# A change to a kernel

A Trainium2 kernel in raw Bass. Each change is traced through the code before it is run; then its result is given, and at the end why.

## The inputs

From the reference program:

~~~python
kernel_name = 'mk_flamingo_gated_d4_seqx_r4_a2a067'
~~~

The reference program's inputs, by name, type and shape:

~~~text
x: float32 [16, 128, 256]
ctx_1024: float32 [16, 128, 256]
fside_Bx1xSxS2_0: float32 [16, 1, 128, 128]
mask_BxSxS2_bk0: bool [16, 128, 128]
mask_BxS2_bk0: bool [16, 128]
g_xattn: float32 [4]
g_ffn: float32 [4]
L0_xattn_Wq: float32 [256, 256]
L0_xattn_bq: float32 [256]
L0_xattn_Wk: float32 [256, 256]
L0_xattn_bk: float32 [256]
L0_xattn_Wv: float32 [256, 256]
L0_xattn_bv: float32 [256]
L0_xattn_Wo: float32 [256, 256]
L0_xattn_bo: float32 [256]
L0_ffn_router_w: float32 [8, 256]
L0_ffn_gate_w: float32 [8, 704, 256]
L0_ffn_up_w: float32 [8, 704, 256]
L0_ffn_down_w: float32 [8, 256, 704]
L1_xattn_Wq: float32 [256, 256]
L1_xattn_bq: float32 [256]
L1_xattn_Wk: float32 [256, 256]
L1_xattn_bk: float32 [256]
L1_xattn_Wv: float32 [256, 256]
L1_xattn_bv: float32 [256]
L1_xattn_Wout: float32 [256, 256]
L1_xattn_bout: float32 [256]
L1_ffn_gate_w: float32 [8, 256]
L1_ffn_gate_bias: float32 [8]
L1_ffn_w1: float32 [8, 512, 256]
L1_ffn_w2: float32 [8, 256, 512]
L1_ffn_w3: float32 [8, 512, 256]
L1_ffn_sw1: float32 [512, 256]
L1_ffn_sw2: float32 [256, 512]
L1_ffn_sw3: float32 [512, 256]
L2_xattn_Wq: float32 [256, 256]
L2_xattn_bq: float32 [256]
L2_xattn_Wk: float32 [256, 256]
L2_xattn_bk: float32 [256]
L2_xattn_Wv: float32 [256, 256]
L2_xattn_bv: float32 [256]
L2_xattn_Wo: float32 [256, 256]
L2_xattn_bo: float32 [256]
L2_ffn_phi_w: float32 [2048, 256]
L2_ffn_phi_b: float32 [2048]
L2_ffn_expert_w: float32 [64, 256, 256]
L2_ffn_expert_b: float32 [64, 256]
L3_xattn_W_Q: float32 [256, 1024]
L3_xattn_W_K: float32 [256, 1024]
L3_xattn_W_V: float32 [256, 1024]
L3_xattn_W_O: float32 [1024, 256]
L3_ffn_Wq: float32 [256, 512]
L3_ffn_bq: float32 [512]
L3_ffn_bn_gamma: float32 [64]
L3_ffn_bn_beta: float32 [64]
L3_ffn_sub_key0: float32 [32, 32]
L3_ffn_sub_key1: float32 [32, 32]
L3_ffn_expert_down: float32 [256, 256]
L3_ffn_expert_up: float32 [256, 256]
~~~

## The kernel

This version passes the check below. Parts that the changes do not touch are left out, as marked.

~~~python
import numpy as np
import concourse.bass as bass
from concourse import mybir
F32, BF16, I32, U8 = mybir.dt.float32, mybir.dt.bfloat16, mybir.dt.int32, mybir.dt.uint8
ALU, ACT, AX = mybir.AluOpType, mybir.ActivationFunctionType, mybir.AxisListType
BYTES = {F32: 4, BF16: 2, I32: 4, U8: 1}
P = 128
B, S, D = 16, 128, 256
T = B * S
KD = D // P
HEADS = 16
EPS = 1e-5
SBUF_END = 229344
BIG = 2.0 ** 100
# ... lines 15 to 21 left out
QH, QD, NKEY, TOPK = 8, 64, 32, 4
class Signal:
    def __init__(self, semaphore, unit, start):
        self.semaphore, self.unit, self.start, self.value = semaphore, unit, start, start
    def up(self):
        self.value += self.unit
        return self.semaphore, self.unit
    def at(self, n):
        return self.semaphore, self.start + n * self.unit
    def now(self):
        return self.semaphore, self.value
class Core:
    def __init__(self, nc, d, out):
        self.nc, self.d, self.out = nc, d, out
        self.signals, self.retired, self.names = {}, [], 0
        self.floor, self.limit, self.at = nc.sbuf_base // 32 * 32 + 32, SBUF_END, 0
        self.ahead = {}
        self.banks = [nc.alloc_psum_tensor(f"bank{i}", [P, 512], F32).ap() for i in range(8)]
        self.freed = [None] * 8
        self.turns, self.turn_bank = 0, {}
        self.x = self.sb("x_residual", [P, B, D])
        self.xn = self.sb("x_normed", [P, B, D])
        self.xnT = self.sb("x_normed_T", [P, KD, T])
        self.ctxT = self.sb("context_T", [P, KD, T])
        self.ident = self.sb("identity", [P, P])
        self.ones = self.sb("ones", [P, P])
        self.before = self.sb("strictly_before", [P, P])
        self.neg_ident = self.sb("minus_identity", [P, P], BF16)
# ... lines 50 to 55 stand in the diff
        self.meanvar = self.sb("ln_mean_var", [P, B, 2])
        self.vareps = self.sb("ln_var_eps", [P, B])
        self.rstd = self.sb("ln_rstd", [P, B])
        self.vstep = self.named("vector_step")
        self.astep = self.named("scalar_step")
        self.gstep = self.named("gpsimd_step")
        self.consts = self.named("constants_set")
        self.gates_loaded = self.named("gates_loaded", 16)
        self.gates_set = self.named("gates_set")
        self.x_loaded = [self.named(f"x_loaded{i}", 16) for i in range(8)]
        self.ctx_loaded = [self.named(f"context_loaded{i}", 16) for i in range(4)]
        self.ln_var = self.named("ln_variance")
        self.ln_rstd = self.named("ln_rstd")
        self.xn_ready = self.named("x_normed")
        self.xn_turned = self.named("x_normed_turned")
        self.xnT_ready = self.named("x_normed_T")
        self.x_gated = self.named("x_with_output_bias")
# ... lines 73 to 84 left out
    def sb(self, name, shape, dtype=F32):
        ap, self.floor = self.place(name, shape, dtype, self.floor)
        return ap
# ... lines 88 to 90 left out
    def tmp(self, name, shape, dtype=F32):
        ap, self.at = self.place(name, shape, dtype, self.at)
# ... lines 93 to 95 left out
        return self.nc.dram_tensor(name, shape, dtype, kind="Internal").ap()
    def take(self, *banks):
        for event in {self.freed[i] for i in banks if self.freed[i]}:
            self.nc.tensor.wait_ge(*event)
        for i in banks:
            self.freed[i] = None
    def turn(self, key):
        i = self.turn_bank[key] = 6 + self.turns % 2
        self.turns += 1
        self.take(i)
        return i
    def transpose(self, out, in_):
        return self.nc.tensor.transpose(out, in_, self.ident)
    def ln_stats(self, b):
        v = self.nc.vector
        v.bn_stats(self.stats[:, b, :], self.x[:, b, :]).then_inc(*self.vstep.up())
        v.wait_ge(*self.vstep.now())
        v.bn_aggr(self.meanvar[:, b, :], self.stats[:, b, :]).then_inc(*self.ln_var.up())
    def ln_power(self, s, b):
        g = self.nc.gpsimd
        g.wait_ge(*self.ln_var.at(s * B + b + 1))
        g.tensor_scalar(self.vareps[:, b:b + 1], self.meanvar[:, b, 1:2], EPS, None, ALU.add).then_inc(*self.gstep.up())
        g.wait_ge(*self.gstep.now())
        g.tensor_tensor(self.rstd[:, b:b + 1], self.vareps[:, b:b + 1], self.half_power[:, 0:1],
                        ALU.pow).then_inc(*self.ln_rstd.up())
    def ln_apply(self, s, b):
        v = self.nc.vector
        v.wait_ge(*self.ln_rstd.at(s * B + b + 1))
        v.tensor_scalar(self.xn[:, b, :], self.x[:, b, :], self.meanvar[:, b, 0:1], self.rstd[:, b:b + 1],
                        ALU.subtract, ALU.mult).then_inc(*self.xn_ready.up())
    def ln_turn(self, s, b):
        t = self.nc.tensor
        i = self.turn(("ln", s, b))
        t.wait_ge(*self.xn_ready.at(s * B + b + 1))
        self.transpose(self.banks[i][:, 0:P], self.xn[:, b, 0:P])
        self.transpose(self.banks[i][:, P:2 * P], self.xn[:, b, P:2 * P]).then_inc(*self.xn_turned.up())
        self.freed[i] = self.xnT_ready.at(s * B + b + 1)
    def ln_keep(self, s, b):
        a = self.nc.scalar
        bank = self.banks[self.turn_bank["ln", s, b]]
        a.wait_ge(*self.xn_turned.at(s * B + b + 1))
        a.activation(self.xnT[:, :, b * P:(b + 1) * P], bank[:, 0:KD * P].rearrange("p (k t) -> p k t", k=KD),
                     ACT.Copy).then_inc(*self.xnT_ready.up())
    def update(self, b, y, gate):
        self.nc.vector.scalar_tensor_tensor(
            self.x[:, b, :], y, self.gates[:, gate:gate + 1], self.x[:, b, :], ALU.mult, ALU.add).then_inc(*self.vstep.up())
class Begin:
    s = 0
    def __init__(self, c):
        self.c = c
    def pool(self):
        c, g = self.c, self.c.nc.gpsimd
        for m, value in ((c.ident, 0.0), (c.identb, 0.0), (c.neg_ident, 0.0), (c.ones, 1.0), (c.onesb, 1.0),
                         (c.half_power, -0.5)):
            g.memset(m, value).then_inc(*c.consts.up())
        g.wait_ge(*c.consts.at(6))
        for m, value in ((c.ident, 1.0), (c.identb, 1.0), (c.neg_ident, -1.0)):
            g.affine_select(out=m, in_=m, compare_op=ALU.not_equal, fill=value, base=0,
                            pattern=[[-1, P]], channel_multiplier=1).then_inc(*c.consts.up())
        g.affine_select(out=c.before, in_=c.ones, compare_op=ALU.is_gt, fill=0.0, base=0,
                        pattern=[[1, P]], channel_multiplier=-1).then_inc(*c.consts.up())
    def dve(self):
        c, v = self.c, self.c.nc.vector
        v.wait_ge(*c.consts.at(10))
# ... lines 160 to 165 stand in the diff
    def act(self):
# ... lines 167 to 173 stand in the diff
    def sp(self):
        c, q = self.c, self.c.nc.sync
        q.dma_start(c.gates[:, 0:4], c.d["g_xattn"].to_broadcast([P, 4])).then_inc(*c.gates_loaded.up())
        q.dma_start(c.gates[:, 4:8], c.d["g_ffn"].to_broadcast([P, 4])).then_inc(*c.gates_loaded.up())
        self.load_x(0)
        self.load_x(2)
    def sp_rest(self):
        c, q = self.c, self.c.nc.sync
        for g in range(4):
            cols = slice(g * 4 * P, (g + 1) * 4 * P)
            q.dma_start(c.ctxT[:, :, cols], c.d["ctxT"][:, :, cols]).then_inc(*c.ctx_loaded[g].up())
            if g < 3:
                self.load_x(4 * g + 4)
                self.load_x(4 * g + 6)
    def tail_dve(self, k):
        c = self.c
        if k < B:
            if k % 2 == 0:
                c.nc.vector.wait_ge(*c.x_loaded[k // 2].at(1))
            c.ln_stats(k)
        if 2 <= k < B + 2:
            c.ln_apply(0, k - 2)
    def tail_pool(self, k):
        if k < B:
            self.c.ln_power(0, k)
    def tail_pe(self, k):
        if 2 <= k < B + 2:
            self.c.ln_turn(0, k - 2)
    def tail_act(self, k):
        if 2 <= k < B + 2:
            self.c.ln_keep(0, k - 2)
    def attention_may_begin(self, engine):
        pass
    def all_taken(self, engine):
        pass
class Attention:
    def __init__(self, c, layer, dk, group, scale, mask, tail, ahead):
        self.c, self.layer, self.dk, self.group, self.scale, self.mask = c, layer, dk, group, scale, mask
        self.tail, self.ahead = tail, ahead
        self.s = 2 * layer
        small = self.small = dk == 16
        self.bias = small
# ... lines 216 to 218 left out
        tok = self.tok = group * P
        c.at = c.floor
        t = c.tmp
        self.wq, self.wk, self.wv = t("wq", [P, KD, width]), t("wk", [P, KD, width]), t("wv", [P, KD, width])
        self.wo = t("wo", [P, tiles, D])
# ... lines 224 to 230 left out
            self.kT = [t("kT", [P, tiles, tok]) for _ in range(2)]
# ... lines 232 to 234 left out
        self.probs = [t("probsT", [P, 4, P]) for _ in range(4)]
        self.maxes = [t("row_max", [P, 2, 4], BF16) for _ in range(2)]
        self.recips = [t("recips", [P, HEADS]) for _ in range(2)]
        self.o_row = [t("attn_out", [P, HEADS, dk]) for _ in range(2)]
        self.o_col = [t("attn_outT", [P, tiles, P]) for _ in range(2)]
        if self.bias:
            self.bq, self.bk = t("bq", [P, tiles]), t("bk", [P, tiles])
# ... lines 242 to 254 left out
        sig = c.named
        self.weights_loaded = sig("attention_weights", 16)
        self.projected = sig("projected")
# ... lines 258 to 261 left out
        self.v_kept = sig("values")
        self.ones_set = sig("values_ones")
        self.scored, self.maxed = sig("scores_for_max"), sig("row_maxima")
        self.shifted, self.exped = sig("scores_less_max"), sig("probabilities")
        self.weighed, self.o_kept = sig("values_weighed"), sig("attention_normed")
        self.o_turned, self.o_col_kept = sig("attention_turned"), sig("attention_T")
        self.o_projected = sig("attention_projected")
        self.gbo_set = sig("gated_output_bias")
# ... lines 270 to 276 left out
    def projections(self, g):
        keys, queries = ([(g, kind, m) for m in range(self.tiles)] for kind in "kq")
        values = [(g, "v", (bi, h)) for bi in range(self.group) for h in range((self.width + 511) // 512)]
        if g:
            return keys + queries + values
        return keys + values + queries if self.layer else queries + keys + values
    def order_projections(self):
        groups, units = B // self.group, 2 * B
        self.first = self.projections(0)
        early = [x for x in self.projections(1) if x[1] != "q"] if self.small else []
        self.early = early
        self.behind = {u: [] for u in range(units + 9)}
        todo = []
        for u in range(units):
            b, pair = u // 2, u % 2
            if b % self.group == 0 and pair == 0:
                if b // self.group + 1 < groups:
                    todo = [x for x in self.projections(b // self.group + 1) if x not in early]
# ... lines 295 to 297 left out
        order = self.first + early + [x for u in range(units) for x in self.behind[u]]
        self.place_of = {x: i for i, x in enumerate(order)}
# ... lines 300 to 302 left out
    def operands(self, h, b, exact):
        g, bi = b // self.group, b % self.group
# ... lines 305 to 311 left out
    def pe_project(self, x):
        c, t, (g, kind, m) = self.c, self.c.nc.tensor, x
        tok, i = self.tok, self.c.turn((self.layer, x))
        bank = c.banks[i]
        if kind == "v":
            bi, half = m
            b = g * self.group + bi
            cols = min(self.width, 512)
# ... lines 320 to 327 left out
        src, w = (c.ctxT, self.wk) if kind == "k" else (c.xnT, self.wq)
# ... lines 329 to 340 left out
    def pe_scores_for_max(self, u):
# ... lines 342 to 349 left out
                t.wait_ge(*self.qb_kept.at(max(self.narrow_of[g, x, self.tiles - 1] for x in "qk") + 1))
# ... lines 351 to 367 left out
        c.freed[0] = c.freed[1] = self.maxed.at(u + 1)
    def pe_scores_for_exp(self, u, products):
# ... lines 370 to 389 left out
        c.freed[2] = c.freed[3] = self.exped.at(u + 1)
    def pe_times_v(self, u):
        c, t = self.c, self.c.nc.tensor
        b, pair = u // 2, u % 2
        g, bi = b // self.group, b % self.group
# ... lines 395 to 442 left out
        c.freed[i] = c.ln_var.at((self.s + 1) * B + b + 1)
    def pe(self):
        c, units = self.c, 2 * B
# ... lines 446 to 475 left out
        c, a, (g, kind, m) = self.c, self.c.nc.scalar, x
        bank = c.banks[c.turn_bank[self.layer, x]]
        tok, dst = self.tok, g % 2
# ... lines 479 to 520 left out
    def act_exp(self, u):
        c, a = self.c, self.c.nc.scalar
        a.wait_ge(*self.shifted.at(u + 1))
        if u >= 2:
            a.wait_ge(*self.weighed_at(u - 2))
        for j in range(2):
            a.activation(self.probs[2 * (u % 2) + j].rearrange("p h q -> p (h q)"), c.banks[2 + j],
                         ACT.Exp, scale=self.scale).then_inc(*(self.exped if j else c.astep).up())
    def act(self):
        c, units = self.c, 2 * B
# ... lines 531 to 553 left out
    def dve_project(self, x):
        c, v, (g, kind, m) = self.c, self.c.nc.vector, x
        bank = c.banks[c.turn_bank[self.layer, x]]
        tok, dst = self.tok, g % 2
        if kind == "v":
            if not self.bias:
                return
            bi = m[0]
# ... lines 562 to 572 left out
        y, part = self.raw[n % 2], self.parts[n // 2 % 2]
# ... lines 574 to 581 left out
    def dve_max(self, u):
        c, v = self.c, self.c.nc.vector
        v.wait_ge(*self.scored.at(u + 1))
        if u >= 2:
            v.wait_ge(*self.shifted.at(u - 1))
        for j in range(2):
            v.tensor_reduce(self.maxes[u % 2][:, j, :], c.banks[j].rearrange("p (h k) -> p h k", h=4),
                            AX.X, ALU.max).then_inc(*(self.maxed if j else c.vstep).up())
    def dve_normalize(self, b, r):
# ... lines 591 to 607 left out
    def dve_out(self, b):
        c, v = self.c, self.c.nc.vector
        i = c.turn_bank[self.layer, "out", b]
        v.wait_ge(*self.o_projected.at(b + 1))
        if self.bias:
            v.wait_ge(*c.x_gated.at(self.layer * B + b + 1))
        c.update(b, c.banks[i][:, 0:D], self.layer)
        v.wait_ge(*c.vstep.now())
        c.ln_stats(b)
    def dve(self):
        c, v, units = self.c, self.c.nc.vector, 2 * B
# ... lines 619 to 666 left out
    def pool_pair(self, b):
# ... lines 668 to 671 left out
        for n, dst in enumerate((self.r_q[i], self.r_k[i])):
# ... lines 673 to 680 left out
    def pool(self):
        c, g, units = self.c, self.c.nc.gpsimd, 2 * B
# ... lines 683 to 707 left out
    def sp_pair(self, b):
        c, q, i = self.c, self.c.nc.sync, b % 2
        if b >= 2:
            q.wait_ge(*self.pair_biased.at(b - 1))
            q.wait_ge(*self.any_set.at(b - 1))
        for n, (rel, keep) in enumerate((("rel", "keep"), ("relT", "keepT"))):
            q.dma_start(self.rel[i][n], c.d[rel][b]).then_inc(*self.pair_loaded[i].up())
            q.dma_start(self.keep[i][n], c.d[keep][b]).then_inc(*self.pair_loaded[i].up())
    def sp_store_parts(self, x):
        q, (g, kind, m) = self.c.nc.sync, x
        q.wait_ge(*self.lo_kept.at(self.narrow_of[x] + 1))
        if g >= 2:
            q.wait_ge(*self.stack_loaded[kind][g % 2].at(TERMS * (g // 2)))
        q.dma_start(self.parts_dram[kind][g % 2].rearrange("s (m p) c -> p s m c", p=P),
                    self.parts[self.narrow_of[x] // 2 % 2]).then_inc(*self.parts_stored[kind][g % 2].up())
    def sp_load_stack(self, kind, g):
        q, dk, i = self.c.nc.sync, self.dk, g % 2
        q.wait_ge(*self.parts_stored[kind][i].at(g // 2 + 1))
        if g >= 2:
            q.wait_ge(*self.weighed_at(2 * (g - 1) * self.group - 1))
        for s, which in enumerate(QPARTS if kind == "q" else KPARTS):
            q.dma_start(self.stack[kind][i][s * dk:(s + 1) * dk, :, :],
                        self.parts_dram[kind][i][which].rearrange("(d h) c -> d h c", d=dk)).then_inc(*self.stack_loaded[kind][i].up())
    def sp(self):
        c, q, d, units = self.c, self.c.nc.sync, self.c.d, 2 * B
        pre = f"L{self.layer}_"
# ... lines 734 to 738 left out
        for dst, src in loads:
            q.dma_start(dst, src).then_inc(*self.weights_loaded.up())
# ... lines 741 to 747 left out
        last = self.tiles - 1
# ... lines 749 to 759 left out
            self.sp_load_stack("k", 1)
        for u in range(units):
            if u == self.ahead_unit():
                self.tail.all_taken(q)
                self.ahead.ahead_sp()
            if self.mask == "pairs" and u % 2 == 1 and u // 2 + 3 < B:
                self.sp_pair(u // 2 + 3)
            if self.small:
                for x in self.behind[u - 1] if u else ():
                    if x[1] != "v" and x[2] == last:
                        self.sp_load_stack(x[1], x[0])
# ... lines 771 to 776 stand in the diff
        self.s = 2 * layer + 1
        self.shared = layer == 1
        self.gate = 4 + layer
        self.blocks = T * topk // P + experts - 1
        self.chunks = -(-inter // P)
        self.last_rows = inter - (self.chunks - 1) * P
        self.wide = KD * 2 * inter + self.chunks * D
        self.groups, n = [], 0
        while n < self.chunks:
            k = 2 if n + 2 < self.chunks or (n + 2 == self.chunks and self.last_rows == P) else 1
            self.groups.append(list(range(n, n + k)))
# ... lines 788 to 790 left out
        c.limit = SBUF_END - 512
# ... lines 792 to 796 left out
    def ahead_dve(self):
        if self.layer == 0:
            self.c.bias_parts.dve()
    def ahead_sp(self):
# ... lines 801 to 803 left out
        q.dma_start(self.router, c.d[f"L{self.layer}_router"]).then_inc(*self.router_loaded.up())
        if self.shared:
            q.dma_start(self.bias8, c.d["L1_gate_bias"].to_broadcast([P, 8])).then_inc(*self.router_loaded.up())
            q.dma_start(self.shared_w, c.d["L1_shared"]).then_inc(*self.shared_loaded.up())
    def begin(self, front):
        c, topk, blocks, sig = self.c, self.topk, self.blocks, self.c.named
        self.front = front
        c.at = c.floor
        c.limit = SBUF_END
# ... lines 813 to 815 left out
        self.attention_limit, c.limit = c.limit, min(c.limit, self.ahead_limit)
# ... lines 817 to 819 left out
        self.cols = [t("block_T", [P, KD, P]) for _ in range(2)]
# ... lines 821 to 825 left out
        self.zeros = t("zeros", [P, 2 * D])
# ... lines 827 to 852 left out
        c.limit = self.attention_limit
# ... lines 854 to 860 left out
        c.freed[o] = self.cols_kept.at(i + 1)
    def pe_up(self, s):
        c, t, inter = self.c, self.c.nc.tensor, self.inter
        kind, i = self.steps[s]
# ... lines 865 to 885 left out
    def pe_down(self, s):
        c, t = self.c, self.c.nc.tensor
        kind, i = self.steps[s]
# ... lines 889 to 897 left out
        c.freed[o] = self.y_kept.at(s + 1)
    def pe(self):
# ... lines 900 to 913 left out
        c.freed[0] = c.freed[1] = self.pos_set.at(self.topk)
        for s in range(len(self.steps) + 1):
            if s < len(self.steps):
                kind, i = self.steps[s]
# ... lines 918 to 929 left out
        for s, (kind, i) in enumerate(self.steps):
# ... lines 931 to 1043 left out
        kind, i = self.steps[s]
        bank = c.banks[4 + s % 2][:, 0:D]
# ... lines 1046 to 1139 left out
    def attention_may_begin(self, engine):
        engine.wait_ge(*self.y_kept.at(len(self.steps)))
        for i in range(self.blocks - 3, self.blocks):
            engine.wait_ge(*self.y_stored[i % 3].at(i // 3 + 1))
    def all_taken(self, engine):
        engine.wait_ge(*self.tile_done.at(B * self.topk))
# ... lines 1146 to 1161 left out
    def tail_pool(self, k):
        if k < B:
            for m in range((k + 7) * self.topk, min((k + 8) * self.topk, B * self.topk)):
                self.pool_gather(m)
            self.c.ln_power(self.s + 1, k)
    def tail_pe(self, k):
        if 2 <= k < B + 2:
            self.c.ln_turn(self.s + 1, k - 2)
    def tail_act(self, k):
        if 2 <= k < B + 2:
            self.c.ln_keep(self.s + 1, k - 2)
class BiasParts:
    def __init__(self, c):
        self.c = c
        c.limit = SBUF_END
        self.y, self.part = c.high("slot_bias", [ST, P]), c.high("slot_bias_parts", [ST, 3, P], BF16)
        self.dram = c.dram("phi_b_parts", [3, SLOTS], BF16)
        self.loaded, self.split, self.stored = (c.named("slot_bias_loaded", 16), c.named("slot_bias_split"),
                                                c.named("slot_bias_stored", 16))
# ... lines 1181 to 1189 left out
    def sp(self):
        c, q = self.c, self.c.nc.sync
        q.dma_start(self.y, c.d["phi_b"].rearrange("a (s p) -> (a s) p", p=P)).then_inc(*self.loaded.up())
        q.wait_ge(*self.split.at(1))
        q.dma_start(self.dram.rearrange("n (s p) -> s n p", p=P), self.part).then_inc(*self.stored.up())
        q.wait_ge(*self.stored.at(1))
class Soft:
    s = 5
    def __init__(self, c):
        self.c = c
        c.limit = SBUF_END
        self.phi, self.phi_at = c.high("phiT", [P, KD, SLOTS]), c.limit
        self.phib = c.high("phi_b_parts", [3, SLOTS], BF16)
        self.low = c.limit
        self.phi_loaded = c.named("phi_loaded", 16)
    def ahead_dve(self):
        pass
    def ahead_sp(self):
        q = self.c.nc.sync
        q.dma_start(self.phib, self.c.bias_parts.dram).then_inc(*self.phi_loaded.up())
        q.dma_start(self.phi, self.c.d["phiT"]).then_inc(*self.phi_loaded.up())
    def begin(self, front):
        c, sig, self.front = self.c, self.c.named, front
        self.group, self.nd, self.ne = 4, 6, 3
        c.at, c.limit = c.floor, self.low
# ... lines 1215 to 1229 left out
        c.limit = SBUF_END
        c.at = self.phi_at
        self.xtT = t("slots_normed_T", [P, KD, SLOTS])
        c.at = lg_at
        self.yt = t("slot_outputs", [P, ST, D])
        c.at = comb_at
        self.ew = [t("expert_w", [P, 4, KD, D]) for _ in range(self.ne)]
        c.at = disp_at
# ... lines 1238 to 1286 left out
        c.freed[o] = self.sums_kept.at(n + 1)
# ... lines 1288 to 1294 left out
        c.freed[i] = self.xtT_kept.at(s + 1)
# ... lines 1296 to 1306 left out
        c.freed[o] = self.yt_made.at(s + 1)
# ... lines 1308 to 1383 left out
    def dve_weights(self, b):
# ... lines 1385 to 1388 left out
        L, W = self.lg[b % 2], self.disp[b % self.nd]
# ... lines 1390 to 1418 left out
        target, src = self.acc[:, j:j + 2, :], c.banks[4 + n % 2].rearrange("p (s d) -> p s d", d=D)
# ... lines 1420 to 1523 left out
    def attention_may_begin(self, engine):
        engine.wait_ge(*self.c.xnT_ready.at((self.s + 2) * B))
    def all_taken(self, engine):
        pass
    def tail_pe(self, k):
        pass
    def tail_act(self, k):
        pass
    def tail_dve(self, k):
        pass
    def tail_pool(self, k):
        pass
class Peer:
# ... lines 1537 to 1540 left out
        c.limit, c.at = SBUF_END, c.floor
        t = c.tmp
        self.wq, self.down, self.up = t("wq", [P, KD, QH * QD]), t("downT", [P, KD, D]), t("up", [P, 2, D])
        self.bq, self.gamma, self.beta = t("bq", [P, self.QT]), t("gamma", [P, 1]), t("beta", [P, 1])
        self.keys = t("keys", [P, 32])
# ... lines 1546 to 1548 left out
    def ahead_dve(self):
        pass
# ... lines 1551 to 1564 left out
        c, sig, QT, NG = self.c, self.c.named, self.QT, self.NG
        c.at = self.weights_end
        t = c.tmp
        self.keysq, self.kn = t("keys_sq", [P, 32]), t("key_norm", [P, 1])
        self.kdiag, self.kT = t("keys_diag", [P, P]), t("keys_diag_T", [P, P])
# ... lines 1570 to 1590 left out
        self.q_made, self.q_kept, self.q_stat = sig("peer_queries"), sig("peer_queries_kept"), sig("query_stats")
# ... lines 1592 to 1629 left out
        c.freed[sbank] = self.s_kept.at(b + 1)
# ... lines 1631 to 1635 left out
        c.freed[nbank] = self.n_kept.at(b + 1)
    def pe_experts(self, b):
        t = self.c.nc.tensor
        bank = self.misc(("experts", b))
# ... lines 1640 to 1648 left out
        bank = self.misc(("out", b))
# ... lines 1650 to 1654 left out
    def pe(self):
# ... lines 1656 to 1668 left out
        bank = self.misc("keys")
# ... lines 1670 to 1674 left out
        bank = self.misc("moments")
# ... lines 1676 to 1703 left out
    def act(self):
# ... lines 1705 to 1707 left out
        for g in range(4):
            for m in range(QT):
                n = g * QT + m
                a.wait_ge(*self.q_made.at(n + 1))
                a.activation(self.q[:, m, g * 512:(g + 1) * 512], c.banks[n % 4], ACT.Identity,
                             bias=self.bq[:, m:m + 1]).then_inc(*self.q_kept.up())
# ... lines 1714 to 1820 left out
    def dve_out(self, b):
        c = self.c
        c.nc.vector.wait_ge(*self.out_made.at(b + 1))
        c.nc.vector.scalar_tensor_tensor(c.x[:, b, :], self.misc_bank(("out", b))[:, 0:D], c.gates[:, 7:8], c.x[:, b, :],
                                         ALU.mult, ALU.add).then_inc(*self.x_out.up())
# ... lines 1826 to 1834 left out
    def dve_rest(self, b):
# ... lines 1836 to 1840 left out
        v.tensor_reduce(self.restw[b % 2], halves[:, 0, :, D // NKEY:], AX.XY, ALU.add).then_inc(*self.rest_made.up())
# ... lines 1842 to 1854 left out
    def pool_norms(self, b):
        c, g = self.c, self.c.nc.gpsimd
        g.wait_ge(*self.n_kept.at(b + 1))
        g.tensor_tensor(self.inv[b % 2], self.inv[b % 2], c.half_power[:, 0:1].to_broadcast([P, self.NG]), ALU.pow).then_inc(*self.inv_made.up())
    def pool(self):
        c, g, NG, rows = self.c, self.c.nc.gpsimd, self.NG, D // NKEY
        spread = lambda m: m[:, :, None].to_broadcast([P, NG, NKEY])
        g.wait_ge(*self.front.o_projected.at(B))
# ... lines 1863 to 1871 left out
        for b in range(B):
# ... lines 1873 to 1876 left out
            g.tensor_tensor(self.ex, s, self.v8[:, :, 0:1].to_broadcast([P, NG, NKEY]), ALU.subtract).then_inc(*self.less_made.up())
# ... lines 1878 to 1880 left out
            g.tensor_tensor(s, s, spread(self.zsum), ALU.mult).then_inc(*self.w_made.up())
            halves = s.rearrange("p (h c) k -> p c h k", c=2)
            first = halves[:, 0, :, 0:rows][:, :, :, None].to_broadcast([P, QH, rows, NKEY])
# ... lines 1884 to 1887 left out
            g.tensor_tensor(prod.rearrange("p h (i j) -> p h i j", i=rows), first, second, ALU.mult).then_inc(*self.prod_made.up())
            last = prod[:, 0, D - 1:D]
            g.wait_ge(*self.prod_made.at(b + 1))
            g.wait_ge(*self.rest_made.at(b + 1))
            g.tensor_tensor(last, last, rest, ALU.add).then_inc(*self.prod_done.up())
    def sp(self):
        c, q = self.c, self.c.nc.sync
        for b in range(B):
            q.wait_ge(*self.x_out.at(b + 1))
            q.dma_start(c.out[b], c.x[:, b, :]).then_inc(*self.stored.up())
        q.wait_ge(*self.stored.at(B))
def emit(stage):
    stage.pe()
    stage.act()
    stage.dve()
    stage.pool()
    stage.sp()
def program(nc, d, out):
    c = Core(nc, d, out)
    begin = Begin(c)
# ... lines 1908 to 1926 stand in the diff
                 "sorted_x_zeroed", "block_rows_loaded0", "block_rows_loaded1", "block_rows_loaded2",
                 "block_rows_loaded3", "expert_w_loaded0", "expert_w_loaded1", "expert_w_loaded2", "expert_w_loaded3"]
    soft.begin(front)
    emit(soft)
    peer = Peer(c)
    front = Attention(c, 3, 64, 2, 0.125, "keys", soft, peer)
    peer.front = front
    emit(front)
    peer.begin()
    emit(peer)
def laid_out(x):
# ... lines 1938 to 1941 left out
    d["ctxT"] = rows(np.ascontiguousarray(a["ctx_1024"].reshape(T, D).T))
    d["mask_keys"] = a["mask_BxS2_bk0"].reshape(1, T)
    d["rel"] = a["fside_Bx1xSxS2_0"][:, 0]
    d["relT"] = np.ascontiguousarray(d["rel"].transpose(0, 2, 1))
    keep = a["mask_BxSxS2_bk0"]
    d["keep"] = keep
    d["keepT"] = np.ascontiguousarray(keep.transpose(0, 2, 1))
    for n, out_name in ((0, "o"), (1, "out"), (2, "o")):
        for name in ("q", "k", "v", out_name):
            w = a[f"L{n}_xattn_W{name}"]
# ... lines 1952 to 1960 stand in the diff
        d[f"L3_W{name.lower()}"] = rows(a[f"L3_xattn_W_{name}"])
    def experts(gate, up, down):
        n, inter, _ = gate.shape
        both = np.stack([gate, up], 1).reshape(n, 2, inter, KD, P).transpose(0, 4, 3, 1, 2).reshape(n, P, -1)
        chunks = -(-inter // P)
        low = np.zeros((n, chunks * P, D), down.dtype)
        low[:, :inter] = down.transpose(0, 2, 1)
        low = low.reshape(n, chunks, P, D).transpose(0, 2, 1, 3).reshape(n, P, -1)
        return np.concatenate([both, low], 2).reshape(n * P, -1)
    d["L0_experts"] = experts(a["L0_ffn_gate_w"], a["L0_ffn_up_w"], a["L0_ffn_down_w"])
# ... lines 1971 to 1997 left out
~~~

## The check

Each version is built for the chip and then run in the instruction-level simulator with its race detector on. The run must end, and the outputs must be finite and agree with the reference within bounds. A version can fail by a data race, a semaphore race, a deadlock, NaN or inf, wrong values, a read of memory that it has not written, or a refusal by the build. The simulator fills memory that was never written with NaN and refuses most reads of bytes that still belong to an earlier tile.

## Change 1, to the kernel above

~~~diff
--- before.py
+++ after.py
@@ -50,6 +50,7 @@
         self.identb = self.sb("identity_bf16", [P, P], BF16)
         self.onesb = self.sb("ones_bf16", [P, P], BF16)
         self.par = self.sb("lower_upper_half", [P, 2])
+        self.sixteens = self.sb("sixteen_of_64", [P, 4])
         self.gates = self.sb("gates", [P, 8])
         self.half_power = self.sb("minus_half", [P, B])
         self.stats = self.sb("ln_stats", [P, B, 6])
@@ -160,6 +161,8 @@
         halves = c.ident.rearrange("p (c r) -> p c r", c=2)
         for i in range(2):
             v.tensor_reduce(c.par[:, i:i + 1], halves[:, i, :], AX.X, ALU.add).then_inc(*c.consts.up())
+        v.tensor_reduce(c.sixteens, c.ident.rearrange("p (c i r) -> p i c r", c=2, i=4), AX.XY, ALU.add).then_inc(*c.consts.up())
+        v.wait_ge(*c.consts.at(13))
         v.wait_ge(*c.gates_set.at(1))
     def pe(self):
         self.c.nc.tensor.wait_ge(*self.c.consts.at(10))
@@ -167,7 +170,7 @@
         c, a = self.c, self.c.nc.scalar
         a.wait_ge(*c.gates_loaded.at(2))
         a.activation(c.gates, c.gates, ACT.Tanh).then_inc(*c.gates_set.up())
-        a.wait_ge(*c.consts.at(12))
+        a.wait_ge(*c.consts.at(13))
     def load_x(self, b):
         c = self.c
         c.nc.sync.dma_start(c.x[:, b:b + 2, :], c.d["x"][b:b + 2].rearrange("b s d -> s b d")).then_inc(*c.x_loaded[b // 2].up())
@@ -771,6 +774,384 @@
                 for x in self.behind[u]:
                     if x[1] != "v" and x[2] == last:
                         self.sp_store_parts(x)
+class SmallAttention:
+    def __init__(self, c, layer, mask, tail, ahead, limit):
+        self.c, self.layer, self.mask, self.tail, self.ahead = c, layer, mask, tail, ahead
+        self.s, self.group, self.scale = 2 * layer, 4, 0.25
+        self.tok = 4 * P
+        c.at, c.limit = c.floor, limit
+        t = c.tmp
+        self.wq, self.wk, self.wv = t("wq", [P, KD, D]), t("wk", [P, KD, D]), t("wv", [P, KD, D])
+        self.wo = t("wo", [P, KD, D])
+        self.bq, self.bk = t("bq", [P, KD]), t("bk", [P, KD])
+        self.bv, self.gbo = t("bv", [P, D]), t("gated_bo", [P, D])
+        self.bq4 = t("bq_of_one_head", [P, KD, 4])
+        self.ones2 = t("ones_of_two_heads", [P, 2, 32])
+        self.q4 = [t("queries_of_one_head", [P, KD, 4, self.tok]) for _ in range(2)]
+        self.kT = [t("keys_T", [P, KD, self.tok]) for _ in range(2)]
+        self.v2 = [t("values_of_two_heads", [P, self.group, HEADS, 32]) for _ in range(2)]
+        self.probs = [t("probsT", [P, 2, 4, P]) for _ in range(2)]
+        self.maxes = [t("row_max", [P, 2, 4], BF16) for _ in range(2)]
+        self.recips = t("recips", [P, KD * P])
+        self.o_col = [t("attn_outT", [P, KD, P]) for _ in range(2)]
+        if mask:
+            self.rel = [[t("rel", [P, P]) for _ in range(2)] for _ in range(2)]
+            self.keep = [[t("keep", [P, P], U8) for _ in range(2)] for _ in range(2)]
+            self.neg, self.kept = t("neg", [P, P]), t("kept", [P, P])
+            self.r_q = [t("bias_qk", [P, P], BF16) for _ in range(2)]
+            self.r_k = [t("bias_kq", [P, P]) for _ in range(2)]
+        sig = c.named
+        self.weights_loaded = sig("attention_weights", 16)
+        self.set_up = sig("attention_tables")
+        self.projected = sig("projected")
+        self.q_kept, self.k_kept, self.v_kept = sig("queries"), sig("keys"), sig("values")
+        self.scored, self.maxed = sig("scores_for_max"), sig("row_maxima")
+        self.shifted, self.exped = sig("scores_less_max"), sig("probabilities")
+        self.weighed, self.o_kept = sig("values_weighed"), sig("attention_normed")
+        self.o_projected = sig("attention_projected")
+        self.gbo_set = sig("gated_output_bias")
+        if mask:
+            self.pair_loaded = [sig(f"pair_loaded{i}", 16) for i in range(2)]
+            self.pair_biased = sig("pair_bias")
+        self.order_projections()
+    def projections(self, g):
+        keys, queries = ([(g, kind, m) for m in range(KD)] for kind in "kq")
+        values = [(g, "v", bi) for bi in range(self.group)]
+        if g:
+            return keys + queries + values
+        return keys + values + queries if self.layer else queries + keys + values
+    def order_projections(self):
+        groups, units = B // self.group, 2 * B
+        self.first = self.projections(0)
+        self.early = [x for x in self.projections(1) if x[1] != "q"]
+        self.behind = {u: [] for u in range(units + 8)}
+        for g in range(groups - 1):
+            todo = [x for x in self.projections(g + 1) if x not in self.early]
+            for n, x in enumerate(todo):
+                self.behind[2 * self.group * g + 1 + n * (2 * self.group - 2) // len(todo)].append(x)
+        order = self.first + self.early + [x for u in range(units) for x in self.behind[u]]
+        self.place_of = {x: i for i, x in enumerate(order)}
+        self.count_of = {}
+        for kind in "qkv":
+            self.count_of.update({x: i + 1 for i, x in enumerate(x for x in order if x[1] == kind)})
+    def keeper(self, x):
+        return {"q": self.q_kept, "k": self.k_kept, "v": self.v_kept}[x[1]].at(self.count_of[x])
+    def pe_project(self, x):
+        c, t, (g, kind, m) = self.c, self.c.nc.tensor, x
+        i = c.turn((self.layer, x))
+        bank = c.banks[i]
+        c.freed[i] = self.keeper(x)
+        if kind == "v":
+            b = g * self.group + m
+            if self.layer == 0 and b % 4 == 0:
+                t.wait_ge(*c.ctx_loaded[b // 4].at(1))
+            for k in range(KD):
+                mm = t.matmul(bank[:, 0:D], c.ctxT[:, k, b * P:(b + 1) * P], self.wv[:, k, :], start=k == 0, stop=k == KD - 1)
+            mm.then_inc(*self.projected.up())
+            return
+        src, w = (c.ctxT, self.wk) if kind == "k" else (c.xnT, self.wq)
+        if kind == "q":
+            t.wait_ge(*c.xnT_ready.at(self.s * B + (g + 1) * self.group))
+        elif self.layer == 0:
+            t.wait_ge(*c.ctx_loaded[g].at(1))
+        for k in range(KD):
+            mm = t.matmul(bank, w[:, k, m * P:(m + 1) * P], src[:, k, g * self.tok:(g + 1) * self.tok],
+                          start=k == 0, stop=k == KD - 1)
+        mm.then_inc(*self.projected.up())
+    def pe_scores_for_max(self, u):
+        c, t = self.c, self.c.nc.tensor
+        b, m = u // 2, u % 2
+        g, ts = b // self.group, slice(b % self.group * P, (b % self.group + 1) * P)
+        if b % self.group == 0 and m == 0:
+            t.wait_ge(*self.keeper((g, "q", KD - 1)))
+            t.wait_ge(*self.keeper((g, "k", KD - 1)))
+        if self.mask and m == 0:
+            t.wait_ge(*self.pair_biased.at(b + 1))
+        c.take(0, 1)
+        if self.mask:
+            for j in range(2):
+                t.matmul(c.banks[j].rearrange("p (h k) -> p h k", h=4), c.identb,
+                         self.r_q[b % 2][:, None, :].to_broadcast([P, 4, P]), start=True, stop=False, skip_group_check=True)
+        for i in range(4):
+            for j in range(2):
+                r = slice(64 * j, 64 * j + 64)
+                mm = t.matmul(c.banks[j][:, i * P:(i + 1) * P], self.q4[g % 2][r, m, i, ts], self.kT[g % 2][r, m, ts],
+                              start=not self.mask and i == 0, stop=True, skip_group_check=True)
+        mm.then_inc(*self.scored.up())
+        c.freed[0] = c.freed[1] = self.maxed.at(u + 1)
+    def pe_scores_for_exp(self, u):
+        c, t = self.c, self.c.nc.tensor
+        b, m = u // 2, u % 2
+        g, ts = b // self.group, slice(b % self.group * P, (b % self.group + 1) * P)
+        c.take(2, 3)
+        if self.mask:
+            for j in range(2):
+                t.matmul(c.banks[2 + j].rearrange("p (h q) -> p h q", h=4), c.ident,
+                         self.r_k[b % 2][:, None, :].to_broadcast([P, 4, P]), start=True, stop=False, skip_group_check=True)
+        t.wait_ge(*self.maxed.at(u + 1))
+        for j in range(2):
+            for i in range(4):
+                t.matmul(c.banks[2 + j][:, i * P:(i + 1) * P], self.maxes[u % 2][:, j, i:i + 1].to_broadcast([P, P]), c.neg_ident,
+                         start=not self.mask and i == 0, stop=False, skip_group_check=True)
+        for j in range(2):
+            r = slice(64 * j, 64 * j + 64)
+            mm = t.matmul(c.banks[2 + j].rearrange("p (h q) -> p h q", h=4), self.kT[g % 2][r, m, ts], self.q4[g % 2][r, m, :, ts],
+                          start=False, stop=True, skip_group_check=True)
+        mm.then_inc(*self.shifted.up())
+        c.freed[2] = c.freed[3] = self.exped.at(u + 1)
+    def pe_times_v(self, u):
+        c, t = self.c, self.c.nc.tensor
+        b, m = u // 2, u % 2
+        g, bi = b // self.group, b % self.group
+        o = 4 + b % 2
+        if u == 0:
+            t.wait_ge(*self.set_up.at(6))
+        if m == 0:
+            c.take(o)
+            t.wait_ge(*self.keeper((g, "v", bi)))
+        t.wait_ge(*self.exped.at(u + 1))
+        for part in range(2):
+            cols = slice((2 * part + m) * P, (2 * part + m + 1) * P)
+            for ab in range(2):
+                for j in range(4):
+                    h = 8 * m + 2 * j + ab
+                    w = self.ones2[:, ab, :] if part else self.v2[g % 2][:, bi, h, :]
+                    mm = t.matmul(c.banks[o][32 * j:32 * j + 32, cols], w, self.probs[u % 2][:, j // 2, 2 * (j % 2) + ab, :],
+                                  start=m == 0 and part == 0 and ab == 0, stop=ab == 1, skip_group_check=True)
+        mm.then_inc(*self.weighed.up())
+        if m == 1:
+            c.freed[o] = self.o_kept.at(b + 1)
+    def pe_out_project(self, b):
+        c, t = self.c, self.c.nc.tensor
+        i = c.turn((self.layer, "out", b))
+        t.wait_ge(*self.o_kept.at(b + 1))
+        for x in range(KD):
+            mm = t.matmul(c.banks[i][:, 0:D], self.o_col[b % 2][:, x, :], self.wo[:, x, :], start=x == 0, stop=x == KD - 1)
+        mm.then_inc(*self.o_projected.up())
+        c.freed[i] = c.ln_var.at((self.s + 1) * B + b + 1)
+    def pe(self):
+        c, units = self.c, 2 * B
+        c.nc.tensor.wait_ge(*self.weights_loaded.at(8))
+        k = 0
+        for x in self.first:
+            if x[1:] == ("q", 0):
+                for k in range(self.group + 2):
+                    self.tail.tail_pe(k)
+                k += 1
+            self.pe_project(x)
+        for x in self.early:
+            self.pe_project(x)
+        for u in range(units + 8):
+            if u >= 7 and u % 2 == 1 and u // 2 - 3 < B:
+                c.ln_turn(self.s + 1, u // 2 - 3)
+            for _ in range(2):
+                self.tail.tail_pe(k)
+                k += 1
+            if u < units:
+                self.pe_scores_for_max(u)
+            if 2 <= u <= units + 1:
+                self.pe_times_v(u - 2)
+            if 1 <= u <= units:
+                self.pe_scores_for_exp(u - 1)
+            for x in self.behind[u]:
+                self.pe_project(x)
+            if u >= 4 and u % 2 == 0 and u // 2 - 2 < B:
+                self.pe_out_project(u // 2 - 2)
+    def act_project(self, x):
+        c, a, (g, kind, m) = self.c, self.c.nc.scalar, x
+        if kind == "v":
+            return
+        bank = c.banks[c.turn_bank[self.layer, x]]
+        a.wait_ge(*self.projected.at(self.place_of[x] + 1))
+        if g >= 2:
+            a.wait_ge(*self.shifted.at(2 * (g - 1) * self.group))
+        if kind == "k":
+            a.activation(self.kT[g % 2][:, m, :], bank, ACT.Identity, bias=self.bk[:, m:m + 1]).then_inc(*self.k_kept.up())
+            return
+        for i in range(4):
+            a.activation(self.q4[g % 2][:, m, i, :], bank, ACT.Identity, scale=c.sixteens[:, i:i + 1],
+                         bias=self.bq4[:, m, i:i + 1]).then_inc(*(self.q_kept if i == 3 else c.astep).up())
+    def act_exp(self, u):
+        c, a = self.c, self.c.nc.scalar
+        a.wait_ge(*self.shifted.at(u + 1))
+        if u >= 2:
+            a.wait_ge(*self.weighed.at(u - 1))
+        for j in range(2):
+            a.activation(self.probs[u % 2][:, j].rearrange("p h q -> p (h q)"), c.banks[2 + j],
+                         ACT.Exp, scale=self.scale).then_inc(*(self.exped if j else c.astep).up())
+    def act(self):
+        c, units = self.c, 2 * B
+        self.tail.attention_may_begin(c.nc.scalar)
+        c.nc.scalar.wait_ge(*self.weights_loaded.at(8))
+        c.nc.scalar.wait_ge(*self.set_up.at(6))
+        k = 0
+        for x in self.first:
+            if x[1:] == ("q", 0):
+                for k in range(self.group + 2):
+                    self.tail.tail_act(k)
+                k += 1
+            self.act_project(x)
+        for x in self.early:
+            self.act_project(x)
+        for u in range(units + 8):
+            if u >= 7 and u % 2 == 1 and u // 2 - 3 < B:
+                c.ln_keep(self.s + 1, u // 2 - 3)
+            for _ in range(2):
+                self.tail.tail_act(k)
+                k += 1
+            if 1 <= u <= units:
+                self.act_exp(u - 1)
+            for x in self.behind[u]:
+                self.act_project(x)
+    def dve_project(self, x):
+        c, v, (g, kind, bi) = self.c, self.c.nc.vector, x
+        if kind != "v":
+            return
+        bank = c.banks[c.turn_bank[self.layer, x]]
+        v.wait_ge(*self.projected.at(self.place_of[x] + 1))
+        if g >= 2:
+            v.wait_ge(*self.weighed.at(2 * (g - 1) * self.group))
+        apart = self.v2[g % 2][:, bi].rearrange("p (j a) (x d) -> p j (a x) d", a=2, d=16)[:, :, 0:4:3, :]
+        v.tensor_tensor(apart, bank[:, 0:D].rearrange("p (j a d) -> p j a d", a=2, d=16),
+                        self.bv.rearrange("p (j a d) -> p j a d", a=2, d=16), ALU.add).then_inc(*self.v_kept.up())
+    def dve_max(self, u):
+        c, v = self.c, self.c.nc.vector
+        v.wait_ge(*self.scored.at(u + 1))
+        if u >= 2:
+            v.wait_ge(*self.shifted.at(u - 1))
+        for j in range(2):
+            last = j == 1 and not self.mask
+            v.tensor_reduce(self.maxes[u % 2][:, j, :], c.banks[j].rearrange("p (h k) -> p h k", h=4),
+                            AX.X, ALU.max).then_inc(*(self.maxed if last else c.vstep).up())
+        if self.mask:
+            v.wait_ge(*c.vstep.now())
+            v.tensor_scalar(self.maxes[u % 2], self.maxes[u % 2], -BIG / 2, None, ALU.max).then_inc(*self.maxed.up())
+    def dve_normalize(self, b):
+        c, v = self.c, self.c.nc.vector
+        bank = c.banks[4 + b % 2]
+        v.wait_ge(*self.weighed.at(2 * b + 2))
+        if b >= 2:
+            v.wait_ge(*self.o_projected.at(b - 1))
+        sums = bank[:, KD * P:2 * KD * P]
+        if self.mask:
+            v.tensor_scalar(self.recips, sums, 1e-30, None, ALU.max).then_inc(*c.vstep.up())
+            v.wait_ge(*c.vstep.now())
+            sums = self.recips
+        v.reciprocal(self.recips, sums).then_inc(*c.vstep.up())
+        v.wait_ge(*c.vstep.now())
+        v.tensor_tensor(self.o_col[b % 2].rearrange("p t q -> p (t q)"), bank[:, 0:KD * P], self.recips,
+                        ALU.mult).then_inc(*self.o_kept.up())
+    def dve_out(self, b):
+        c, v = self.c, self.c.nc.vector
+        i = c.turn_bank[self.layer, "out", b]
+        v.wait_ge(*self.o_projected.at(b + 1))
+        v.wait_ge(*c.x_gated.at(self.layer * B + b + 1))
+        c.update(b, c.banks[i][:, 0:D], self.layer)
+        v.wait_ge(*c.vstep.now())
+        c.ln_stats(b)
+    def dve(self):
+        c, v, units = self.c, self.c.nc.vector, 2 * B
+        self.tail.attention_may_begin(v)
+        v.wait_ge(*self.weights_loaded.at(8))
+        for m in range(KD):
+            v.tensor_scalar(self.bq4[:, m, :], c.sixteens, self.bq[:, m:m + 1], None, ALU.mult).then_inc(*self.set_up.up())
+        v.tensor_scalar(self.gbo, self.gbo, c.gates[:, self.layer:self.layer + 1], None, ALU.mult).then_inc(*self.gbo_set.up())
+        k = 0
+        for x in self.first:
+            if x[1:] == ("q", 0):
+                for k in range(self.group + 2):
+                    self.tail.tail_dve(k)
+                k += 1
+            self.dve_project(x)
+        for x in self.early:
+            self.dve_project(x)
+        for u in range(units + 8):
+            if u >= 6 and u % 2 == 0 and u // 2 - 3 < B:
+                c.ln_apply(self.s + 1, u // 2 - 3)
+            for _ in range(2):
+                self.tail.tail_dve(k)
+                k += 1
+            if u == 12:
+                self.ahead.ahead_dve()
+            if u < units:
+                self.dve_max(u)
+            if 2 <= u <= units + 1 and u % 2 == 1:
+                self.dve_normalize(u // 2 - 1)
+            for x in self.behind[u]:
+                self.dve_project(x)
+            if u >= 4 and u % 2 == 0 and u // 2 - 2 < B:
+                self.dve_out(u // 2 - 2)
+    def pool_pair(self, b):
+        c, g, i = self.c, self.c.nc.gpsimd, b % 2
+        g.wait_ge(*self.pair_loaded[i].at(4 * (b // 2 + 1)))
+        if b >= 2:
+            g.wait_ge(*self.shifted.at(2 * (b - 2) + 2))
+        for n, dst in enumerate((self.r_q[i], self.r_k[i])):
+            g.tensor_scalar(self.neg, self.keep[i][n], BIG, -BIG, ALU.mult, ALU.add).then_inc(*c.gstep.up())
+            g.tensor_copy(self.kept, self.keep[i][n]).then_inc(*c.gstep.up())
+            g.wait_ge(*c.gstep.now())
+            g.tensor_tensor(self.rel[i][n], self.rel[i][n], self.kept, ALU.mult).then_inc(*c.gstep.up())
+            g.wait_ge(*c.gstep.now())
+            g.tensor_tensor(dst, self.rel[i][n], self.neg, ALU.add).then_inc(*(self.pair_biased if n else c.gstep).up())
+            if n == 0:
+                g.wait_ge(*c.gstep.now())
+    def pool(self):
+        c, g, units = self.c, self.c.nc.gpsimd, 2 * B
+        self.tail.attention_may_begin(g)
+        g.memset(self.ones2, 0.0).then_inc(*c.gstep.up())
+        for m in self.v2:
+            zeros = m.rearrange("p b (j a) c -> p b j (a c)", a=2)[:, :, :, 16:48]
+            g.memset(zeros, 0.0).then_inc(*self.set_up.up())
+        g.wait_ge(*c.gstep.now())
+        g.memset(self.ones2[:, 0, 0:16], 1.0).then_inc(*self.set_up.up())
+        g.memset(self.ones2[:, 1, 16:32], 1.0).then_inc(*self.set_up.up())
+        k = 0
+        for x in self.first:
+            if x[1:] == ("q", 0):
+                for k in range(self.group + 2):
+                    self.tail.tail_pool(k)
+                k += 1
+        if self.mask:
+            self.pool_pair(0)
+        for u in range(units + 8):
+            if u >= 4 and u % 2 == 0 and u // 2 - 2 < B:
+                b = u // 2 - 2
+                g.wait_ge(*c.xn_ready.at(self.s * B + b + 1))
+                if b == 0:
+                    g.wait_ge(*self.gbo_set.at(1))
+                g.tensor_tensor(c.x[:, b, :], c.x[:, b, :], self.gbo, ALU.add).then_inc(*c.x_gated.up())
+                c.ln_power(self.s + 1, b)
+            for _ in range(2):
+                self.tail.tail_pool(k)
+                k += 1
+            if self.mask and u < units and u % 2 == 1 and u // 2 + 1 < B:
+                self.pool_pair(u // 2 + 1)
+    def sp_pair(self, b):
+        c, q, i = self.c, self.c.nc.sync, b % 2
+        if b >= 2:
+            q.wait_ge(*self.pair_biased.at(b - 1))
+        for n, (rel, keep) in enumerate((("rel", "keep"), ("relT", "keepT"))):
+            q.dma_start(self.rel[i][n], c.d[rel][b]).then_inc(*self.pair_loaded[i].up())
+            q.dma_start(self.keep[i][n], c.d[keep][b]).then_inc(*self.pair_loaded[i].up())
+    def sp(self):
+        c, q, d, units = self.c, self.c.nc.sync, self.c.d, 2 * B
+        pre = f"L{self.layer}_"
+        self.tail.attention_may_begin(q)
+        for dst, src in ((self.wk, d[pre + "Wk"]), (self.wv, d[pre + "Wv"]), (self.wq, d[pre + "Wq"]), (self.wo, d[pre + "Wo"]),
+                         (self.bq, d[pre + "bq"]), (self.bk, d[pre + "bk"]),
+                         (self.bv, d[pre + "bv"].to_broadcast([P, D])), (self.gbo, d[pre + "bo"].to_broadcast([P, D]))):
+            q.dma_start(dst, src).then_inc(*self.weights_loaded.up())
+        if self.layer == 0:
+            self.tail.sp_rest()
+        if self.mask:
+            for b in range(3):
+                self.sp_pair(b)
+        for u in range(units):
+            if u == 12:
+                self.tail.all_taken(q)
+                self.ahead.ahead_sp()
+            if self.mask and u % 2 == 1 and u // 2 + 3 < B:
+                self.sp_pair(u // 2 + 3)
 class Moe:
     def __init__(self, c, layer, experts, inter, topk):
         self.c, self.layer, self.experts, self.inter, self.topk = c, layer, experts, inter, topk
@@ -1908,19 +2289,17 @@
     emit(begin)
     c.bias_parts = BiasParts(c)
     moe0 = Moe(c, 0, E0, I0, 1)
-    front = Attention(c, 0, 16, 4, 0.25, None, begin, moe0)
+    front = SmallAttention(c, 0, False, begin, moe0, c.limit)
     emit(front)
     moe0.begin(front)
     emit(moe0)
     moe1 = Moe(c, 1, E1, I1, 2)
-    c.limit = moe0.attention_limit
-    front = Attention(c, 1, 16, 4, 0.25, "pairs", moe0, moe1)
+    front = SmallAttention(c, 1, True, moe0, moe1, moe0.attention_limit)
     emit(front)
     moe1.begin(front)
     emit(moe1)
     soft = Soft(c)
-    c.limit = min(c.limit, moe1.attention_limit)
-    front = Attention(c, 2, 16, 4, 0.25, None, moe1, soft)
+    front = SmallAttention(c, 2, False, moe1, soft, moe1.attention_limit)
     emit(front)
     c.retired = ["route_tables", "router_logits", "router_prob", "picks", "ranks", "block_experts", "token_places",
                  "block_turned", "block_T", "gate_and_up", "silu", "hidden", "down", "block_out", "experts_added",
@@ -1952,9 +2331,6 @@
             short = name[0]
             w = w if n == 0 else w.T
             b = a[f"L{n}_xattn_b{name}"]
-            if short in "qk":
-                w = w.reshape(D, HEADS, -1).transpose(0, 2, 1).reshape(D, D)
-                b = np.ascontiguousarray(b.reshape(HEADS, -1).T).reshape(D)
             d[f"L{n}_W{short}"] = rows(np.ascontiguousarray(w))
             d[f"L{n}_b{short}"] = column(b) if short in "qk" else b[None]
     for name in "QKVO":
~~~

### Trace

1. The diff, hunk by hunk.
 - Tile `sixteens` [P,4] is added to `Core`, 16 bytes per partition.
 - `Begin.dve` gains a `tensor_reduce` into `sixteens`, a `consts` increment and a wait for 13.
 - `Begin.act` waits for 13 `consts` instead of 12.
 - `SmallAttention` is new: q4, kT, v2, probs, maxes, recips and o_col tiles; banks 0-1, 2-3, 4-5, and 6-7 through `turn`; many semaphores; all five engine streams. It shares `ln_var`, `ln_rstd`, `xn_ready`, `xnT_ready` and `x_gated`.
 - `program` builds it for layers 0, 1 and 2 with the limit as an argument.
 - The host no longer reorders Wq/Wk columns or biases across heads.

2. `sixteens`: are the values and counts right? The view `"p (c i r) -> p i c r"` has c=2, i=4, r=16. Reducing XY of the identity gives 1 where (p mod 64)//16 == i. `consts` receives 6 memsets, 3 selects for the identities, 1 for `before`, 2 for `par` and 1 new, so 13. Both waits at 13 match. It closes.

3. Query layout: does a tile select one head? Without the host reorder, partition p of tile m holds head 8m + p//16. `scale=c.sixteens[:, i:i+1]` with bias `bq4` keeps head 4j+i of each 64-row half and zeroes the rest. `self.q4[g % 2][r, m, i, ts]` against `kT[r, m, ts]` therefore scores head 8m+4j+i. It closes.

4. PSUM flags for the scores. Unmasked, bank j has `start` at i=0 only, which clears the bank's bits. Columns i=1..3 then find clear bits and overwrite, as the Trainium skill's PSUM page gives for disjoint columns. Masked, the bias matmul starts all 512 columns and the rest add. Rows 0-63 write bank 0 (or 2) and rows 64-127 bank 1 (or 3), so the two row tiles never share a bank. It closes.

5. `pe_times_v`: h = 8m+2j+ab reads `probs[..., j // 2, 2*(j%2)+ab]`, which is 4(j//2)+2(j%2)+ab = 2j+ab. `start` is set once per quadrant j (m=0, part=0, ab=0). Later columns overwrite on ab=0 and add on ab=1. `v2` gets positions 0 and 3 from DVE and zeros in 16:48 from Pool, disjoint. `set_up` gets 2 from DVE and 4 from Pool, matching `at(6)`. It closes.

6. Buffer reuse: for g=2, act waits `shifted.at(8)`, the end of group 0's units, issued by PE at u=8, while the projection sits at u=9 or later. Values wait `weighed.at(8)`, from `pe_times_v(7)` at u=9, and stand at u=12 or later. Masked pairs: `pool_pair(b)` waits `shifted.at(2(b-2)+2)`, both units of b-2. These close.

7. Shared counters with the tail, layer 0. In each stream the first loop runs k=0..5, then `k += 1` gives 6. Two tails per u follow: u=0 has 6,7; u=1 has 8,9; u=2 has 10,11; u=3 has 12,13; u=4 has 14,15; u=5 has 16,17.

 `ln_var`: DVE at u=4 runs `tail_dve(14)` and `tail_dve(15)`, bringing the count to 16, and only then `dve_out(0)`, giving 17. `ln_power(1, 0)` waits for 1·16+0+1 = 17. It agrees.

 `xn_ready`: DVE applies LN 14 and 15 at u=5 and stage s+1 begins at u=6. The DVE order agrees.

8. `ln_rstd`: does Pool increment it in the order the waits count? The Pool loop at u=4 reads, in order:
 `if u >= 4 and u % 2 == 0 and u // 2 - 2 < B:` ... `c.ln_power(self.s + 1, b)`
 and after that `self.tail.tail_pool(k)` twice. At u=4 b is 0 and k is 14.
 - Before u=4 Pool has done `ln_power(0, 0..13)`, so `ln_rstd` is 14.
 - At u=4 `ln_power(1, 0)` comes first and its `pow` raises `ln_rstd` to 15, writing `rstd[:, 0:1]`.
 - Only then does `ln_power(0, 14)` write `rstd[:, 14:15]` and raise it to 16, and `ln_power(0, 15)` raises it to 17.

9. Does `ln_power(1, 0)` really get through at that point, or do the engines block? It needs `ln_var` 17. DVE at u=4 needs `ln_rstd` 13 and 14 for `ln_apply(0, 12)` and `(0, 13)`, which powers 12 and 13 gave at u=3. `dve_out(0)` needs `x_gated` 1, which Pool issues before `ln_power(1, 0)`, and `o_projected` 1, which PE issues at u=4 after `ln_turn(0, 12)` and `(0, 13)`; from DVE those need only `xn_ready` 14. No cycle arises; 17 is reached.

10. The reader: DVE's next act after `dve_out(0)` is u=5, an odd trip with no stage-1 `ln_apply`. `tail_dve(16)` calls `ln_apply(0, 14)`: `v.wait_ge(*self.ln_rstd.at(s * B + b + 1))`, that is 15. The increment that meets it is `ln_power(1, 0)`'s. DVE then reads `self.rstd[:, b:b + 1]` with b=14 as a pointer scalar, while Pool still has a `tensor_scalar`, a `gstep` wait and a `pow` to run before that column is written.

 Could another wait order the two? `ln_apply` holds only this one, and no DVE wait between `dve_out(0)` and it names a later Pool event. The read of column 14 and Pool's write of it are unordered. In layer 0 the column has also never been written before, so NaN is likely to be read. `ln_apply(0, 15)` has the same shift: 16 is met by `ln_power(0, 14)`.

11. The same arrangement recurs in layers 1 and 2, where `Moe.tail_pool` calls `ln_power(self.s + 1, k)` after the stage's own power at u=4. There the stale value would be finite.

12. Remaining places. Space: q4 takes 32768 bytes, v2 16384, kT and probs 8192 each, and the four weights 8192 together, moderate beside the four 16 KiB resident tensors; the total against `limit` cannot be formed because the definitions of the limits are left out. Fully masked rows give zero sums, held at 1e-30; how the reference treats them is not shown.

13. Weighing: the fault in steps 8 to 10 occurs in layer 0 on every schedule, because program order on Pool fixes the increments. Its `ln_rstd` increments all come from one engine in order, so the semaphore itself is not contested; the wait simply counts the wrong event. The unordered DVE read and Pool write of `rstd[:, 14]` should be reported as a data race, with NaN from the unwritten column the nearest alternative.

Verdict before the run: it fails with a data race (chance of passing: 5 in 100).

### Result

The version read memory that it had not written, or went out of bounds.

~~~text
RuntimeError: Attempt to read data for sbuf tensor ln_rstd_18_66 (id: 23) accessed memory that's uninitialized
~~~

## Trying a fix

Steps 8 to 10 found this: `ln_rstd_18_66` (id 23) is the `rstd` tile, and the uninitialized read fits its column 14. The message gives no column. Pool must issue both trailing `tail_pool` calls before `c.ln_power(self.s + 1, b)`, which restores the counted order for every layer.

~~~diff
--- before.py
+++ after.py
@@ -1115,4 +1115,7 @@
             self.pool_pair(0)
         for u in range(units + 8):
+            for _ in range(2):
+                self.tail.tail_pool(k)
+                k += 1
             if u >= 4 and u % 2 == 0 and u // 2 - 2 < B:
                 b = u // 2 - 2
@@ -1122,7 +1125,4 @@
                 g.tensor_tensor(c.x[:, b, :], c.x[:, b, :], self.gbo, ALU.add).then_inc(*c.x_gated.up())
                 c.ln_power(self.s + 1, b)
-            for _ in range(2):
-                self.tail.tail_pool(k)
-                k += 1
             if self.mask and u < units and u % 2 == 1 and u // 2 + 1 < B:
                 self.pool_pair(u // 2 + 1)
~~~

At u=4 powers 14 and 15 now raise `ln_rstd` to 15 and 16 before stage s+1 raises it to 17. They need `ln_var` 15 and 16, which DVE gives before it waits for `x_gated`, so no cycle should arise. No count or tile size changes. The early stop may have hidden a later fault, most of all in layer 2, whose limit no longer takes the minimum with Soft's, or in masked layer 1. A pass is still likelier. Chance of passing: 75 in 100.

The patched version passed the check.

The run confirms the moved tail calls; the limits and later layers held in the check, and the patched version was not run on a chip. It cures the fault and gives up only an earlier `x_gated` at `u == 4`: from k=16 the printed `tail_pool` bodies do nothing. "Pool must issue both" is too strong, since a separate counter for the tail would also do. "every layer" rests on a left-out `Moe.tail_dve`.

## Why change 1 failed

The rule comes from the code: a count names a column only if Pool increments in the order that the waits number. All stages share one `ln_rstd` counter, and `ln_apply` waits for `s * B + b + 1`, so stage s must have raised all its 16 counts before stage s+1 raises one. Before the change the Pool loop of `Attention` likely kept that order; its lines are left out.

A chip would be harmed (not run): the semaphore lets Vector read a scale that Pool has not written.

The trace in hindsight. Steps 8 to 10 reached the cause; step 13 chose the wrong outcome. It said the read "should be reported as a data race, with NaN from the unwritten column the nearest alternative", though step 10 had just set down that "the column has also never been written before".

What step 13 left unweighed is which of the two accesses comes first. Count 15 releases Vector, while Pool must still run `g.wait_ge(*self.ln_var.at(s * B + b + 1))`, the `tensor_scalar`, a `gstep` wait and the `pow` before column 14 exists. The message shows that the read came first and met unwritten bytes, and the check lists such a read as its own failure. NaN, which step 10 also called likely, was the wrong alternative to rank next: the simulator refused the read.

Step 11 says the same shift recurs in layers 1 and 2. `Moe.tail_pool` shows the Pool side, but the Vector tail is left out, so that part is not confirmed. The patched version puts the Pool increments in order in all three layers.

To carry over. When two stages share one counting semaphore, list the producer's increments in program order at the hand-over trip and match each to the consumer's numbered wait. If a wait is met early on SBUF bytes that have no earlier write, and Vector is likely to read them first, expect an uninitialized read before a race report.
